# A change to a kernel

A Trainium2 kernel in raw Bass. Each change is traced through the code before it is run; then its result is given, and at the end why.

## The inputs

From the reference program:

~~~python
kernel_name = 'mk_adj_resnorm_d2_adj_r2_be4c98'
~~~

The reference program's inputs, by name, type and shape:

~~~text
x: float32 [64, 128, 512]
adj: float32 [128, 128]
L0_gnn_bias: float32 [128]
L1_gnn_W_lang: float32 [512, 512]
L1_gnn_W_grav: float32 [512, 512]
L1_gnn_W_V: float32 [512, 512]
L1_gnn_W_O: float32 [512, 512]
L1_gnn_gate_logit: float32 []
L1_gnn_log_sigma: float32 []
~~~

## The kernel

This version passes the check below. Parts that the changes do not touch are left out, as marked.

~~~python
from contextlib import ExitStack
import concourse.bass as bass
from concourse import mybir
F32 = mybir.dt.float32
F16 = mybir.dt.float16
BF16 = mybir.dt.bfloat16
I32 = mybir.dt.int32
ALU = mybir.AluOpType
ACT = mybir.ActivationFunctionType
AX = mybir.AxisListType
ABSMAX = bass.bass_isa.ReduceOp.absmax
P = 128
EXPONENT = 0x7F800000
def wait(eng, sem, value):
    if not isinstance(value, int) or value > 0:
        eng.wait_ge(sem, value)
def build(nc, x, adj, bias, wlT, wgT, wv, woT, gate, log_sigma, out):
    B, L, NODES = x.shape
    assert L == P and NODES % P == 0
    KB = NODES // P
    GB = 4
    NG = B // GB
    K_NEAR = max(int(NODES * 0.3), 1)
    ROUNDS = 2
    FIRST_GUESS, STEPS = 0.525, (0.2, 0.1, 0.05, 0.025)
    CB = 4
    NC = B // CB
    LG = P // CB
    CL = L // LG
    SLOTS = 6
    assert NG % 2 == 0 and NG >= 4 and NC % 2 == 0 and NC > SLOTS + 2
    N4 = GB * P
    X_HAT = 2.0 ** 12
    S_SCALE = 1.0 / (X_HAT * X_HAT * B)
    X_UP, W_UP, A_UP, H_UP, K_UP = 2.0 ** 13, 2.0 ** 14, 2.0 ** 12, 2.0 ** 8, 2.0 ** 14
    XW_DOWN, Z_DOWN, VO_DOWN, V_DOWN = 2.0 ** -17, 2.0 ** -16, 2.0 ** -22, 2.0 ** -16
    CROSS_DOWN = 2.0 ** -13
    ALPHA = 1.0 / (X_UP * W_UP * XW_DOWN * A_UP)
    Z_UNIT = 1.0 / (H_UP * W_UP * Z_DOWN)
    BETA = 1.0 / (H_UP * W_UP * W_UP * VO_DOWN * W_UP * V_DOWN * K_UP)
    TAKEN, SELF, PAD, ABOVE = -1e30, -2e30, -3e30, 1e20
    NORM_EPS, LN_EPS, ROW_EPS = 1e-12, 1e-5, 1e-8
# ... lines 43 to 45 left out
    with ExitStack() as ctx:
        def sb(name, shape, dt=F32):
            return ctx.enter_context(nc.sbuf_tensor(name, shape, dt))
        def sem(name):
            return ctx.enter_context(nc.semaphore(name))
        bank = [ctx.enter_context(nc.psum_tensor(f"bank{i}", [P, 512], F32)) for i in range(8)]
# ... lines 52 to 57 left out
        PARTS = 3
# ... lines 59 to 99 left out
        stats = sb("stats", [P, GB, 6])
        stats2 = sb("stats2", [P, GB, 6])
        mv = sb("mv", [P, GB, 2])
        mv2 = sb("mv2", [P, GB, 2])
        ln1 = sb("ln1", [P, 5, GB])
# ... lines 105 to 107 left out
        KIB = 1024
# ... lines 109 to 122 left out
        TILES = B * L // P
# ... lines 124 to 127 left out
        S = at(176 * KIB, [KB, NODES])
# ... lines 129 to 135 left out
        A = work[:, :, 0:NODES]
# ... lines 137 to 144 left out
        xg = at(0, [GB, NODES])
# ... lines 146 to 164 left out
        names = """consts_made picks_made const_steps small_in bias_in
            sq_ready ssum_ready nrm_ps nrm_in nrm_ready rinv_made rinv_ready spread_ps xn_ready xn_h_ready xn_l_ready gram_ps cross_out gram_full
            S_ready S_turned work_ready work_filled work_23_ready pick_steps need_ready most_ready var_ready deviation_ready more_steps0 more_steps1 rank_made A_ready stream_done
            w_in0 w_in1 w_in2 w_in3 magn_ready magn_x magn_all_ready magn_guarded magn_root scale_steps scale_ready
            adj_h_ready adj_l_ready w_scaled vo_out vo_magn_ready vo_magn_all vo_guarded vo_root vo_steps vo_up w_h_ready w_l_ready vo_ps vo_scaled
            deg_ps deg_steps deg_in deg_root dinv_ready dinv_ps d_ready an_h_ready an_l_ready an_f
            col_exp col_steps col_ready
            x_in x_scaled x_h_ready x_l_ready xw_ps xw_h_ready xw_l_ready mix_ps mixed y_ready stats_ready
            ln1_var ln1_log ln1_exp ln1_steps ln1_ready h_01_ready h_23_ready hT_ps hT_h_ready hT_l_ready
            zl_ps zl_h_ready zl_l_ready zg_ps zg_h_ready zg_l_ready
            gl_ps gg_ps gl_cross_ps gg_cross_ps gl_cross_out gg_cross_out nl_in nl_log nl_exp nl_steps r_ready dg_ready
            part_steps sq_parted rn_parted sq_rows_ps rn_rows_ps sq_rows_ready rn_rows_ready sq_ps rm_ps hk_ready e_ready graph_steps cf_steps cf_ready k_ready kg_ready cl_ready
            v_ps v_h_ready v_l_ready kT_ps kT_h_ready kT_l_ready out_ps y2_ready
            ln2_var ln2_log ln2_exp ln2_steps o_ready stored stats2_ready nl_steps2 stat1_steps stat2_steps""".split()
        s = {n: sem(n) for n in names}
        x_loaded = [sem(f"x_loaded{i}") for i in range(SLOTS)]
        def three(pe, dst, ah, al, bh, bl, start, stop):
            pe.matmul(dst, ah, bh, start=start, stop=False)
            pe.matmul(dst, ah, bl, start=False, stop=False)
            return pe.matmul(dst, al, bh, start=False, stop=stop)
        def h_rows(g, b):
            return s[("h_01_ready", "h_23_ready")[b // (GB // 2)]], g * (GB // 2) + (b % (GB // 2) + 1)
        def per_item(c):
            return c.unsqueeze(2).broadcast_to([P, GB, P])
        def for_items(m):
            return m.unsqueeze(1).broadcast_to([P, GB, P])
        block = ctx.enter_context(nc.Block())
        @block.sync
        def _(sp):
            for c in range(SLOTS):
                sp.dma_start(xc[c], x_chunk[c]).then_inc(x_loaded[c], 16)
            sp.dma_start(adj_sb[:], adj).then_inc(s["small_in"], 16)
            sp.dma_start(bias_c[:], bias).then_inc(s["small_in"], 16)
            sp.dma_start(gate_c[:], gate.broadcast_to([P, 1])).then_inc(s["small_in"], 16)
            sp.dma_start(ls_c[:], log_sigma.broadcast_to([P, 1])).then_inc(s["small_in"], 16)
            for c in range(SLOTS, NC):
                sp.wait_ge(s["xn_l_ready"], c - SLOTS + 1)
                sp.dma_start(xc[c % SLOTS], x_chunk[c]).then_inc(x_loaded[c % SLOTS], 16)
            sp.wait_ge(s["ssum_ready"], NC)
            sp.dma_start(w_raw[0], wlT.rearrange("(k p) e -> p k e", p=P)).then_inc(s["w_in0"], 16)
            sp.dma_start(w_raw[1], wgT.rearrange("(k p) e -> p k e", p=P)).then_inc(s["w_in1"], 16)
            sp.wait_ge(s["xn_l_ready"], NC)
            sp.dma_start(w_raw[2], wv.rearrange("(k p) e -> p k e", p=P)).then_inc(s["w_in2"], 16)
            sp.dma_start(w_raw[3], woT.rearrange("(k p) e -> p k e", p=P)).then_inc(s["w_in3"], 16)
            sp.wait_ge(s["gram_ps"], 4)
            sp.dma_start(xg, x_group[0]).then_inc(s["x_in"], 16)
            def load_x(g):
                sp.wait_ge(s["y_ready"], g * GB)
                sp.wait_ge(s["x_h_ready"], g)
                sp.wait_ge(s["x_l_ready"], g)
                sp.dma_start(xg, x_group[g]).then_inc(s["x_in"], 16)
            def store(g):
                sp.wait_ge(s["o_ready"], g * GB + GB)
                sp.dma_start(out_group[g], y2).then_inc(s["stored"], 16)
            load_x(1)
            load_x(2)
            with sp.Fori(0, NG - 3) as g:
                load_x(g + 3)
                store(g)
            store(NG - 3)
            store(NG - 2)
            for b in range(GB):
                sp.wait_ge(s["o_ready"], (NG - 1) * GB + (b + 1))
                sp.dma_start(out_group[NG - 1][:, b, :], y2[:, b, :]).then_inc(s["stored"], 16)
            sp.wait_ge(s["stored"], 16 * (NG - 1 + GB))
        @block.gpsimd
        def _(pool):
# ... lines 232 to 265 left out
            for c in range(NC):
                pool.wait_ge(s["xn_h_ready"], c + 1)
                o = slice(c * CL, (c + 1) * CL)
                pool.tensor_tensor(xn_l[:, o, :], xc[c % SLOTS], xn_h[:, o, :],
                                   ALU.subtract).then_inc(s["xn_l_ready"], 1)
            def weight_low(i, nth):
                pool.wait_ge(s["w_h_ready"], nth)
                raw, hi, lo = [(w_raw[0], wT_h[0], wT_l[0]), (w_raw[1], wT_h[1], wT_l[1]),
                               (w_raw[2], vo_h[0], vo_l[0]), (w_raw[3], vo_h[1], vo_l[1])][i]
                pool.tensor_tensor(lo, raw, hi, ALU.subtract).then_inc(s["w_l_ready"], 1)
            pool.wait_ge(s["need_ready"], 1)
            pool.partition_all_reduce(most[:], guess[:, 9, :], P, ABSMAX).then_inc(s["most_ready"], 1)
# ... lines 278 to 288 left out
            pool.wait_ge(s["adj_h_ready"], 2)
            pool.tensor_tensor(adj_l[:], adj_sb[:], adj_h[:], ALU.subtract).then_inc(s["adj_l_ready"], 1)
            pool.wait_ge(s["x_h_ready"], 1)
            pool.tensor_tensor(x_l, y, x_h, ALU.subtract).then_inc(s["x_l_ready"], 1)
            pool.wait_ge(s["vo_magn_ready"], 1)
            pool.partition_all_reduce(vo_magn[:, 1:2], vo_magn[:, 0:1], P, ABSMAX).then_inc(s["vo_magn_all"], 1)
            pool.wait_ge(s["vo_magn_all"], 1)
            pool.tensor_scalar(vo_magn[:, 1:2], vo_magn[:, 1:2], 1e-30, None, ALU.max).then_inc(s["vo_guarded"], 1)
            weight_low(0, 3)
            weight_low(1, 4)
            pool.wait_ge(s["w_h_ready"], 5)
            pool.tensor_tensor(wT_l[2], vo_raw, wT_h[2], ALU.subtract).then_inc(s["w_l_ready"], 1)
            def part(g, src, parts, used, steps, done):
                wait(pool, used, g)
                for i, (rest, less) in enumerate([(src, None), (part_rest[:, 0, :], src),
                                                  (part_rest[:, 1, :], part_rest[:, 0, :])]):
                    if i:
                        pool.wait_ge(steps[0], g * 8 + (steps[1] + 2 * i - 1))
                        pool.tensor_tensor(rest, less, parts[:, :, i - 1], ALU.subtract).then_inc(steps[0], 1)
                        pool.wait_ge(steps[0], g * 8 + (steps[1] + 2 * i))
                    pool.tensor_tensor(parts[:, :, i], rest, zero[:], ALU.add).then_inc(done if i == 2 else steps[0], 1)
            def graphs(g):
                pool.wait_ge(s["dg_ready"], g * 2 + 2)
                part(g, cf[:, 1, :], sq_parts, s["sq_rows_ps"], (s["part_steps"], 0), s["sq_parted"])
                pool.wait_ge(s["r_ready"], g + 1)
                pool.wait_ge(s["sq_parted"], g + 1)
                part(g, nl[:, 5, :], rn_parts, s["rn_rows_ps"], (s["part_steps"], 4), s["rn_parted"])
                pool.wait_ge(s["cf_ready"], g + 1)
                wait(pool, s["k_ready"], g)
                pool.tensor_tensor(k_g, a_g, per_item(cf[:, 7, :]), ALU.mult).then_inc(s["kg_ready"], 1)
            graphs(0)
            with pool.Fori(1, NG) as g:
                graphs(g)
        @block.tensor
        def _(pe):
            pe.wait_ge(s["consts_made"], 3)
            pe.wait_ge(s["picks_made"], 3)
            def item_sums(c, slot):
                pe.wait_ge(s["ssum_ready"], c + 1)
                wait(pe, s["nrm_in"], c)
                for k in range(KB):
                    mm = pe.matmul(bank[7][:, k * CB:(k + 1) * CB], ssum[slot][:, k * P:(k + 1) * P], item_of[:],
                                   start=True, stop=True)
                mm.then_inc(s["nrm_ps"], 1)
            def spread(c, slot):
                pe.wait_ge(s["rinv_ready"], c + 1)
                wait(pe, s["xn_ready"], c - 1)
                for k in range(KB):
                    mm = pe.transpose(bank[5 + slot][:, k * P:(k + 1) * P],
                                      rinv_rep[:, k, :], ident[:])
                mm.then_inc(s["spread_ps"], 1)
            def cross_product(r, xh, xl, start, stop):
                mine = slice(r * P, (r + 1) * P)
                pe.matmul(cross_ps[r], xh[:, mine], xl[:, mine], start=start, stop=stop, skip_group_check=True)
# ... lines 343 to 363 left out
            def finish_diagonal(r):
                pe.wait_ge(s["cross_out"], r + 1)
                pe.matmul(bank[r][:, 0:P], ident[:], cross[:, r, :], start=False, stop=False, skip_group_check=True)
                pe.matmul(bank[r][:, 0:P], cross[:, r, :], ident[:], start=False, stop=True,
                          skip_group_check=True).then_inc(s["gram_full"], 1)
            def turn(dst, i, j):
                return pe.transpose(dst, S[:, i, j * P:(j + 1) * P], ident[:])
            def rows_01(c, slot, first=False, last=False):
                if not isinstance(c, int) or c + 2 < NC:
                    spread(c + 2, slot)
                pe.wait_ge(s["xn_l_ready"], c + 1)
                gram(c, (0, 1), first=first, ts=range(0, CL // 2))
                if not isinstance(c, int) or c + 3 < NC:
                    item_sums(c + 3, 1 - slot)
                gram(c, (0, 1), last=last, ts=range(CL // 2, CL))
# ... lines 379 to 410 left out
            def project_x(g):
                pe.wait_ge(s["x_l_ready"], g + 1)
                for b in range(GB):
                    wait(pe, s["zl_l_ready"], g * GB - GB + (b + 1) if not isinstance(g, int) or g > 0 else 0)
                    for k in range(KB):
                        mm = three(pe, bank[b][:, k * P:(k + 1) * P],
                                   x_h[:, b, k * P:(k + 1) * P], x_l[:, b, k * P:(k + 1) * P],
                                   adj_h[:], adj_l[:], start=True, stop=True)
                    mm.then_inc(s["xw_ps"], 1)
            def mix_nodes(g):
                for b in range(GB):
                    pe.wait_ge(s["xw_l_ready"], g * GB + (b + 1))
                    wait(pe, s["zg_l_ready"], g * GB - GB + (b + 1) if not isinstance(g, int) or g > 0 else 0)
                    for k in range(KB):
                        if isinstance(g, int) and g == 0 and b == 0:
                            pe.wait_ge(s["an_l_ready"], k + 1)
                        mm = three(pe, bank[b][:], xw_h[:, b, k, :], xw_l[:, b, k, :],
                                   an_h[:, k, :], an_l[:, k, :], start=(k == 0), stop=(k == KB - 1))
                    mm.then_inc(s["mix_ps"], 1)
            h_bank = [bank[4], bank[5], bank[7], bank[3]]
            def turn_h(g, slot, b):
                pe.wait_ge(*h_rows(g, b))
                if b == 3 and not (isinstance(g, int) and g == 0):
                    pe.wait_ge(s["v_l_ready"], g * GB)
                for k in range(KB):
                    mm = pe.transpose(h_bank[b][:, k * P:(k + 1) * P], h[slot][:, b, k * P:(k + 1) * P], ident[:])
                mm.then_inc(s["hT_ps"], 1)
            def project_z(g, i, freed, done):
                for e in range(KB):
                    wait(pe, freed[0], freed[1] + (e + 1))
                    for k in range(KB):
                        mm = three(pe, bank[e][:], wT_h[i][:, k, e * P:(e + 1) * P], wT_l[i][:, k, e * P:(e + 1) * P],
                                   hT_h[:, k, :, :], hT_l[:, k, :, :], start=(k == 0), stop=(k == KB - 1))
                    mm.then_inc(done, 1)
            def inner_products(i, cross_bank, done):
                for b in range(GB):
                    for e in range(KB):
                        first, last = (b == 0 and e == 0), (b == GB - 1 and e == KB - 1)
                        pe.matmul(bank[4 + i][:, b * P:(b + 1) * P], z_h[i][:, e, b, :], z_h[i][:, e, b, :],
                                  start=first, stop=False)
                        mm = pe.matmul(cross_bank[:, b * P:(b + 1) * P], z_h[i][:, e, b, :], z_l[i][:, e, b, :],
                                       start=first, stop=last)
                mm.then_inc(done, 1)
            def add_cross(i, done):
                pe.matmul(bank[4 + i][:], ident_up[:], gram_cross[i], start=False, stop=False)
                for b in range(GB):
                    mm = pe.matmul(bank[4 + i][:, b * P:(b + 1) * P], gram_cross[i][:, b, :], ident_up[:],
                                   start=False, stop=(b == GB - 1))
                mm.then_inc(done, 1)
            def values(g, b, last_group, ks=range(KB)):
                if ks[0] == 0:
                    if last_group:
                        pe.wait_ge(s["zg_l_ready"], g * GB + (b + 1))
                    else:
                        pe.wait_ge(s["mixed"], g * GB + GB + (b + 1))
                for k in ks:
                    mm = three(pe, bank[b][:], hT_h[:, k, b, :], hT_l[:, k, b, :],
                               wT_h[2][:, k, :], wT_l[2][:, k, :], start=(k == 0), stop=(k == KB - 1))
                if ks[-1] == KB - 1:
                    mm.then_inc(s["v_ps"], 1)
            def part_rows(first, parts, done):
                pe.matmul(bank[6][0:GB * PARTS, first:first + P], parts[:].rearrange("p b i -> p (b i)"), ident_b[:],
                          start=True, stop=True).then_inc(done, 1)
            def along_rows(dst, rows, start, done):
                for b in range(GB):
                    mm = pe.matmul(dst[:, b * P:(b + 1) * P], pick_item[:, b, :], rows[:], start=(start and b == 0),
                                   stop=(b == GB - 1), skip_group_check=True)
                mm.then_inc(done, 1)
            def weighted(g, b):
                pe.wait_ge(s["v_l_ready"], g * GB + (b + 1))
                three(pe, bank[b][:], kT_h[:, b, :], kT_l[:, b, :], v_h[:, b, :], v_l[:, b, :],
                      start=True, stop=True).then_inc(s["out_ps"], 1)
            def body(g, slot, has_next):
                pe.wait_ge(s["hT_l_ready"], g * GB + GB)
                if isinstance(g, int) and g == 0:
                    project_z(g, 0, (s["mixed"], 0), s["zl_ps"])
                else:
                    project_z(g, 0, (s["y2_ready"], g * GB - GB), s["zl_ps"])
                if has_next:
                    project_x(g + 1)
                    project_z(g, 1, (s["xw_l_ready"], g * GB + GB), s["zg_ps"])
                    mix_nodes(g + 1)
                else:
                    project_z(g, 1, (s["zl_l_ready"], g * GB), s["zg_ps"])
                pe.wait_ge(s["zg_l_ready"], g * GB + GB)
                inner_products(1, bank[7], s["gg_cross_ps"])
                pe.wait_ge(s["w_l_ready"], 5)
                values(g, 0, not has_next, range(0, 1))
                pe.wait_ge(s["gg_cross_out"], g + 1)
                add_cross(1, s["gg_ps"])
                wait(pe, s["kT_l_ready"], g)
                inner_products(0, bank[6], s["gl_cross_ps"])
                values(g, 0, not has_next, range(1, 2))
                pe.wait_ge(s["gl_cross_out"], g + 1)
                add_cross(0, s["gl_ps"])
                pe.wait_ge(s["sq_parted"], g + 1)
                part_rows(0, sq_parts, s["sq_rows_ps"])
                values(g, 0, not has_next, range(2, KB))
                pe.wait_ge(s["sq_rows_ready"], g + 1)
                along_rows(bank[5], sq_rows, False, s["sq_ps"])
                values(g, 1, not has_next, range(0, KB // 2))
                pe.wait_ge(s["rn_parted"], g + 1)
                part_rows(P, rn_parts, s["rn_rows_ps"])
                values(g, 1, not has_next, range(KB // 2, KB))
                pe.wait_ge(s["rn_rows_ready"], g + 1)
                along_rows(bank[7], rn_rows, True, s["rm_ps"])
                values(g, 2, not has_next)
                values(g, 3, not has_next)
                pe.wait_ge(s["k_ready"], g + 1)
                for b in range(GB):
                    mm = pe.transpose(bank[6][:, b * P:(b + 1) * P], k_mix[:, b, :], ident[:])
                mm.then_inc(s["kT_ps"], 1)
                if has_next:
                    for b in range(GB):
                        turn_h(g + 1, 1 - slot, b)
                pe.wait_ge(s["kT_l_ready"], g + 1)
                for b in range(GB):
                    if b == GB - 1 and has_next:
                        pe.wait_ge(s["hT_l_ready"], g * GB + 2 * GB)
                    weighted(g, b)
            pe.wait_ge(s["vo_out"], KB)
# ... lines 532 to 558 left out
        def _(act):
            def square(c):
                act.wait_ge(x_loaded[c % SLOTS], 16 * (c // SLOTS + 1))
                wait(act, s["ssum_ready"], c - 1)
                act.activation(sq[c % 2], xc[c % SLOTS], ACT.Square).then_inc(s["sq_ready"], 1)
            def root(c):
                act.wait_ge(s["nrm_in"], c + 1)
                act.activation(sqn[:], sqn[:], ACT.Sqrt).then_inc(s["nrm_ready"], 1)
            def repeat(c):
                act.wait_ge(s["rinv_made"], c + 1)
                wait(act, s["spread_ps"], c)
                act.activation(rinv_rep[:].rearrange("p k (b g) -> p (k b) g", b=CB),
                               rinv[:].rearrange("p k b -> p (k b)").unsqueeze(2).broadcast_to([P, KB * CB, LG]),
                               ACT.Copy).then_inc(s["rinv_ready"], 1)
            def high(c):
                act.wait_ge(s["xn_ready"], c + 1)
                act.activation(xn_h[:, c * CL:(c + 1) * CL, :], xc[c % SLOTS], ACT.Copy).then_inc(s["xn_h_ready"], 1)
# ... lines 576 to 587 left out
            def s_out(dst, src):
                act.activation(dst, src, ACT.Copy, scale=S_SCALE).then_inc(s["S_ready"], 1)
            def cross_out(r):
                act.wait_ge(s["gram_ps"], r + 1)
                act.wait_ge(s["spread_ps"], NC)
                act.activation(cross[:, r, :], cross_ps[r], ACT.Copy).then_inc(s["cross_out"], 1)
# ... lines 594 to 599 left out
            def deviation(pair):
                act.wait_ge(s["var_ready"], pair + 1)
                act.activation(guess[:, 3, :], guess[:, 3, :], ACT.Sqrt).then_inc(s["deviation_ready"], 1)
# ... lines 603 to 618 left out
            def weight_high(i, nth):
                hi = [wT_h[0], wT_h[1], vo_h[0], vo_h[1]][i]
                act.activation(w_raw[i], w_raw[i], ACT.Copy, scale=up[:, i:i + 1]).then_inc(s["w_scaled"], 1)
                act.wait_ge(s["w_scaled"], nth)
                act.activation(hi, w_raw[i], ACT.Copy).then_inc(s["w_h_ready"], 1)
# ... lines 624 to 641 left out
            act.wait_ge(s["x_in"], 16)
            act.activation(y, xg, ACT.Copy, scale=up[:, 5:6]).then_inc(s["x_scaled"], 1)
            act.wait_ge(s["x_scaled"], 1)
            act.activation(x_h, y, ACT.Copy).then_inc(s["x_h_ready"], 1)
            def x_high(g):
                act.wait_ge(s["x_in"], g * 16 + 16)
                wait(act, s["xw_ps"], g * GB)
                act.activation(x_h, xg, ACT.Copy, scale=up[:, 5:6]).then_inc(s["x_h_ready"], 1)
            def xw_high(g):
                for b in range(GB):
                    act.wait_ge(s["xw_ps"], g * GB + (b + 1))
                    act.activation(xw_h[:, b, :, :], bank[b][:], ACT.Copy, scale=XW_DOWN).then_inc(s["xw_h_ready"], 1)
            def add_bias(g):
                for b in range(GB):
                    act.wait_ge(s["mix_ps"], g * GB + (b + 1))
                    if not isinstance(g, int) or g > 0:
                        act.wait_ge(*h_rows(g - 1, b))
                    act.activation(y[:, b, :], bank[b][:], ACT.Identity, scale=c1(ALPHA_C),
                                   bias=bias_c[:]).then_inc(s["mixed"], 1)
            def log_exp(g, t, ready, logged, done):
                act.wait_ge(ready, g + 1)
                act.activation(t[:, 1, :], t[:, 0, :], ACT.Ln).then_inc(logged, 1)
                act.wait_ge(logged, g + 1)
                act.activation(t[:, 2, :], t[:, 1, :], ACT.Exp, scale=-0.5).then_inc(done, 1)
# ... lines 666 to 682 left out
            act.wait_ge(s["small_in"], 64)
            act.activation(c1(T0), gate_c[:], ACT.Exp, scale=-1.0).then_inc(s["col_exp"], 1)
            act.activation(c1(T1), ls_c[:], ACT.Exp, scale=-2.0).then_inc(s["col_exp"], 1)
            act.wait_ge(s["d_ready"], 1)
            add_bias(0)
            log_exp(0, ln1, s["ln1_var"], s["ln1_log"], s["ln1_exp"])
            def second_half(g, slot):
                act.wait_ge(s["ln1_ready"], g + 1)
                for b in range(GB // 2, GB):
                    act.activation(h[slot][:, b, :], y[:, b, :], ACT.Identity, scale=ln1[:, 3, b:b + 1],
                                   bias=ln1[:, 4, b:b + 1]).then_inc(s["h_23_ready"], 1)
            def hT_high(g, b):
                act.wait_ge(s["hT_ps"], g * GB + (b + 1))
                act.activation(hT_h[:, :, b, :], bank[(4, 5, 7, 3)[b]][:].rearrange("p (k n) -> p k n", k=KB),
                               ACT.Copy, scale=H_UP).then_inc(s["hT_h_ready"], 1)
            def body(g, slot, has_next, has_second, has_previous):
                def z_high(i, ps, done, e):
                    act.wait_ge(ps, g * GB + (e + 1))
                    act.activation(z_h[i][:, e, :, :], bank[e][:].rearrange("p (b n) -> p b n", b=GB), ACT.Copy,
                                   scale=Z_DOWN).then_inc(done, 1)
                for e in range(KB):
                    z_high(0, s["zl_ps"], s["zl_h_ready"], e)
                    if e == 1 and has_previous:
                        log_exp(g - 1, ln2, s["ln2_var"], s["ln2_log"], s["ln2_exp"])
                if has_next:
                    xw_high(g + 1)
                for e in range(KB):
# ... lines 710 to 712 left out
                def cross_out(i, ps, cross_bank, done):
                    act.wait_ge(ps, g + 1)
                    act.activation(gram_cross[i], cross_bank[:].rearrange("p (b n) -> p b n", b=GB), ACT.Copy,
                                   scale=CROSS_DOWN).then_inc(done, 1)
# ... lines 717 to 720 left out
                act.wait_ge(s["sq_rows_ps"], g + 1)
                wait(act, s["sq_ps"], g)
                act.activation(sq_rows[:], bank[6][0:GB * PARTS, 0:P], ACT.Copy,
                               scale=-0.5).then_inc(s["sq_rows_ready"], 1)
                log_exp(g, nl, s["nl_in"], s["nl_log"], s["nl_exp"])
                def v_high(b):
                    act.wait_ge(s["v_ps"], g * GB + (b + 1))
                    act.activation(v_h[:, b, :], bank[b][:], ACT.Copy, scale=V_DOWN).then_inc(s["v_h_ready"], 1)
                act.wait_ge(s["sq_ps"], g + 1)
                act.wait_ge(s["hk_ready"], g + 1)
                wait(act, s["graph_steps"], g * 4)
                for b in range(GB):
                    ex = act.activation(e_g[:, b, :], bank[5][:, b * P:(b + 1) * P], ACT.Exp,
                                        scale=c1(KAPPA), bias=cf[:, 0, b:b + 1])
                ex.then_inc(s["e_ready"], 1)
                act.wait_ge(s["rn_rows_ps"], g + 1)
                wait(act, s["rm_ps"], g)
                act.activation(rn_rows[:], bank[6][0:GB * PARTS, P:2 * P], ACT.Copy).then_inc(s["rn_rows_ready"], 1)
                v_high(0)
                v_high(1)
                if has_next:
                    second_half(g + 1, 1 - slot)
                v_high(2)
                v_high(3)
                act.wait_ge(s["kT_ps"], g + 1)
                act.activation(kT_h, bank[6][:].rearrange("p (b n) -> p b n", b=GB), ACT.Copy,
                               scale=K_UP).then_inc(s["kT_h_ready"], 1)
                if has_next:
                    for b in range(GB):
                        hT_high(g + 1, b)
                if has_second:
                    x_high(g + 2)
            second_half(0, 0)
            for b in range(GB):
                hT_high(0, b)
            act.wait_ge(s["vo_up"], 1)
            act.activation(vo_raw, vo_raw, ACT.Copy, scale=vo_scale[:, 3:4]).then_inc(s["vo_scaled"], 1)
            act.wait_ge(s["vo_scaled"], 1)
            act.activation(wT_h[2], vo_raw, ACT.Copy).then_inc(s["w_h_ready"], 1)
            x_high(1)
            body(0, 0, True, True, False)
            with act.Fori(0, NG // 2 - 2) as j:
                for t in (1, 2):
                    body(j * 2 + t, t % 2, True, True, True)
            body(NG - 3, (NG - 3) % 2, True, True, True)
            body(NG - 2, (NG - 2) % 2, True, False, True)
            body(NG - 1, (NG - 1) % 2, False, False, True)
            log_exp(NG - 1, ln2, s["ln2_var"], s["ln2_log"], s["ln2_exp"])
        @block.vector
        def _(dve):
            def sum_squares(c):
                dve.wait_ge(s["sq_ready"], c + 1)
                wait(dve, s["nrm_ps"], c - 1)
                dve.tensor_reduce(ssum[c % 2], sq[c % 2].rearrange("p l n -> p n l"), AX.X,
                                  ALU.add).then_inc(s["ssum_ready"], 1)
            def squared_norms(c):
                dve.wait_ge(s["nrm_ps"], c + 1)
                wait(dve, s["rinv_made"], c)
                dve.tensor_scalar(sqn[:].rearrange("p k b -> p (k b)"), bank[7][:, 0:KB * CB], NORM_EPS * NORM_EPS,
                                  0.0, ALU.max, ALU.max, accum_out=chunk_max[:, c:c + 1]).then_inc(s["nrm_in"], 1)
            def inverse_norms(c):
                dve.wait_ge(s["nrm_ready"], c + 1)
                wait(dve, s["rinv_ready"], c)
                dve.reciprocal(rinv[:], sqn[:]).then_inc(s["rinv_made"], 1)
            def normalise(c):
                dve.wait_ge(s["spread_ps"], c + 1)
                dve.wait_ge(s["sq_ready"], c + 1)
                dve.scalar_tensor_tensor(xc[c % SLOTS], xc[c % SLOTS], X_HAT,
                                         bank[5 + c % 2][:].unsqueeze(1).broadcast_to([P, CL, NODES]),
                                         ALU.mult, ALU.mult).then_inc(s["xn_ready"], 1)
# ... lines 791 to 807 left out
            def fill_work(r, done):
                dve.wait_ge(s["S_ready"], done)
                dve.tensor_copy(work[:, r, 0:NODES], S[:, r, :]).then_inc(s["work_ready"], 1)
                dve.wait_ge(s["work_ready"], 1 + 2 * r + 1)
                dve.tensor_tensor(work[:, r, r * P:(r + 1) * P], work[:, r, r * P:(r + 1) * P], self_mark[:],
                                  ALU.add).then_inc(s["work_ready"], 1)
            def x_low(g):
                dve.wait_ge(s["x_h_ready"], g + 1)
                dve.scalar_tensor_tensor(x_l, xg, up[:, 5:6], x_h, ALU.mult,
                                         ALU.subtract).then_inc(s["x_l_ready"], 1)
            def xw_low(g):
                for b in range(GB):
                    dve.wait_ge(s["xw_h_ready"], g * GB + (b + 1))
                    dve.scalar_tensor_tensor(xw_l[:, b, :, :], bank[b][:].rearrange("p (k n) -> p k n", k=KB),
                                             XW_DOWN, xw_h[:, b, :, :], ALU.mult,
                                             ALU.subtract).then_inc(s["xw_l_ready"], 1)
            MEAN, D, VAR, DEV, T, HIGH, COUNT, U, V, NEED, LEFT = range(11)
            def pick(pair, n, between=lambda: None):
# ... lines 826 to 834 left out
                for t in range(2):
                    dve.bn_stats(row_stats[:, t, :], S[:, r0 + t, :]).then_inc(ps, 1)
                n += 2
                dve.wait_ge(ps, n)
# ... lines 839 to 957 left out
            def keep(pair, picked):
                for t in range(2):
                    r = 2 * pair + t
                    dve.wait_ge(s["pick_steps"], picked)
                    dve.scalar_tensor_tensor(A[:, r, :], work[:, r, 0:NODES], TAKEN, S[:, r, :],
                                             ALU.is_equal, ALU.mult).then_inc(s["A_ready"], 1)
# ... lines 964 to 967 left out
            def scales():
                dve.wait_ge(s["magn_root"], 1)
                dve.tensor_scalar(pw[:].bitcast(I32), magn_all[:].bitcast(I32), EXPONENT, None,
                                  ALU.bitwise_and).then_inc(ss, 1)
                dve.wait_ge(ss, 1)
                dve.reciprocal(ipw[:], pw[:]).then_inc(ss, 1)
                dve.wait_ge(ss, 2)
                dve.tensor_scalar(up[:, 0:5], ipw[:, 0:5], W_UP, None, ALU.mult).then_inc(s["scale_ready"], 1)
                dve.tensor_scalar(up[:, 5:6], ipw[:, 5:6], X_UP, None, ALU.mult).then_inc(s["scale_ready"], 1)
# ... lines 977 to 1019 left out
            for i in range(KB):
                dve.scalar_tensor_tensor(A[:, i, :], A[:, i, :], dinv_col[:, i:i + 1], bank[6][:], ALU.mult,
                                         ALU.mult).then_inc(s["an_f"], 1)
                if i:
                    dve.wait_ge(s["an_h_ready"], i)
                    dve.tensor_tensor(an_l[:, i - 1, :], A[:, i - 1, :], an_h[:, i - 1, :],
                                      ALU.subtract).then_inc(s["an_l_ready"], 1)
            dve.wait_ge(s["an_h_ready"], KB)
            dve.tensor_tensor(an_l[:, KB - 1, :], A[:, KB - 1, :], an_h[:, KB - 1, :],
                              ALU.subtract).then_inc(s["an_l_ready"], 1)
            cs = s["col_steps"]
            dve.scalar_tensor_tensor(c1(ALPHA_C), c1(D_POW), ALPHA, c1(D_POW), ALU.mult, ALU.mult).then_inc(cs, 1)
# ... lines 1032 to 1049 left out
            def newton(g, t, exped, steps, dst, per):
                dve.wait_ge(exped, g + 1)
                dve.scalar_tensor_tensor(t[:, 3, :], t[:, 0, :], -0.5, t[:, 2, :], ALU.mult, ALU.mult).then_inc(steps, 1)
                dve.wait_ge(steps, g * per + 1)
                dve.tensor_tensor(t[:, 4, :], t[:, 3, :], t[:, 2, :], ALU.mult).then_inc(steps, 1)
                dve.wait_ge(steps, g * per + 2)
                return dve.scalar_tensor_tensor(dst, t[:, 4, :], 1.5, t[:, 2, :], ALU.add, ALU.mult)
            def moments(g, st, m, var, ready, ln):
                dve.wait_ge(s["consts_made"], 4)
                dve.wait_ge(ready, g * GB + GB)
                for b in range(GB):
                    ag = dve.bn_aggr(m[:, b, :], st[:, b, :])
                ag.then_inc(s["stats_ready"] if m is mv else s["stats2_ready"], 1)
                dve.wait_ge(s["stats_ready"] if m is mv else s["stats2_ready"], g + 1)
                dve.tensor_scalar(ln[:, 0, :], m[:, :, 1], LN_EPS, None, ALU.add).then_inc(var, 1)
            def residual(g):
                for b in range(GB):
                    dve.wait_ge(s["mixed"], g * GB + (b + 1))
                    dve.tensor_tensor(y[:, b, :], y[:, b, :], xg[:, b, :], ALU.add).then_inc(s["y_ready"], 1)
                    if b:
                        dve.wait_ge(s["y_ready"], g * GB + b)
                        dve.bn_stats(stats[:, b - 1, :], y[:, b - 1, :]).then_inc(s["stat1_steps"], 1)
                dve.wait_ge(s["y_ready"], g * GB + GB)
                dve.bn_stats(stats[:, GB - 1, :], y[:, GB - 1, :]).then_inc(s["stat1_steps"], 1)
                moments(g, stats, mv, s["ln1_var"], s["stat1_steps"], ln1)
            def first_norm(g, slot):
                newton(g, ln1, s["ln1_exp"], s["ln1_steps"], ln1[:, 3, :], 3).then_inc(s["ln1_steps"], 1)
                dve.wait_ge(s["ln1_steps"], g * 3 + 3)
                dve.scalar_tensor_tensor(ln1[:, 4, :], mv[:, :, 0], -1.0, ln1[:, 3, :], ALU.mult,
                                         ALU.mult).then_inc(s["ln1_ready"], 1)
                for b in range(GB // 2):
                    dve.tensor_scalar(h[slot][:, b, :], y[:, b, :], mv[:, b, 0:1], ln1[:, 3, b:b + 1], ALU.subtract,
                                      ALU.mult).then_inc(s["h_01_ready"], 1)
            def second_norm(g):
                newton(g, ln2, s["ln2_exp"], s["ln2_steps"], ln2[:, 3, :], 3).then_inc(s["ln2_steps"], 1)
                dve.wait_ge(s["ln2_steps"], g * 3 + 3)
                for b in range(GB):
                    dve.tensor_scalar(y2[:, b, :], y2[:, b, :], mv2[:, b, 0:1], ln2[:, 3, b:b + 1], ALU.subtract,
                                      ALU.mult).then_inc(s["o_ready"], 1)
            def second_residual(g, slot, has_previous):
                if has_previous:
                    dve.wait_ge(s["stored"], g * 16)
                for b in range(GB):
                    dve.wait_ge(s["out_ps"], g * GB + (b + 1))
                    dve.scalar_tensor_tensor(y2[:, b, :], bank[b][:], c1(BETA_C), h[slot][:, b, :], ALU.mult,
                                             ALU.add).then_inc(s["y2_ready"], 1)
                    if b:
                        dve.wait_ge(s["y2_ready"], g * GB + b)
                        dve.bn_stats(stats2[:, b - 1, :], y2[:, b - 1, :]).then_inc(s["stat2_steps"], 1)
                dve.wait_ge(s["y2_ready"], g * GB + GB)
                dve.bn_stats(stats2[:, GB - 1, :], y2[:, GB - 1, :]).then_inc(s["stat2_steps"], 1)
                moments(g, stats2, mv2, s["ln2_var"], s["stat2_steps"], ln2)
            def hT_low(g, b):
                dve.wait_ge(s["hT_h_ready"], g * GB + (b + 1))
                dve.scalar_tensor_tensor(hT_l[:, :, b, :], bank[(4, 5, 7, 3)[b]][:].rearrange("p (k n) -> p k n", k=KB),
                                         H_UP, hT_h[:, :, b, :], ALU.mult,
                                         ALU.subtract).then_inc(s["hT_l_ready"], 1)
            def body(g, slot, has_next, has_second, has_previous):
                def z_low(i, hi, done, e):
                    dve.wait_ge(hi, g * GB + (e + 1))
                    dve.scalar_tensor_tensor(z_l[i][:, e, :, :], bank[e][:].rearrange("p (b n) -> p b n", b=GB),
                                             Z_DOWN, z_h[i][:, e, :, :], ALU.mult,
                                             ALU.subtract).then_inc(done, 1)
                for e in range(KB):
                    z_low(0, s["zl_h_ready"], s["zl_l_ready"], e)
                    if e == 1 and has_previous:
                        second_norm(g - 1)
                if has_next:
                    xw_low(g + 1)
                for e in range(KB):
                    z_low(1, s["zg_h_ready"], s["zg_l_ready"], e)
                if has_next:
                    residual(g + 1)
                gl = bank[4][:].rearrange("p (b n) -> p b n", b=GB)
                gg = bank[5][:].rearrange("p (b n) -> p b n", b=GB)
                gs = s["graph_steps"]
                dve.wait_ge(s["gg_ps"], g + 1)
                dve.tensor_tensor(diag_g, gg, for_items(ident[:]), ALU.mult).then_inc(s["dg_ready"], 1)
                dve.wait_ge(s["dg_ready"], g * 2 + 1)
                dve.tensor_reduce(cf[:, 1, :], diag_g, AX.X, ALU.add).then_inc(s["dg_ready"], 1)
                dve.wait_ge(s["dg_ready"], g * 2 + 2)
                dve.tensor_scalar(cf[:, 0, :], cf[:, 1, :], c1(HK), None, ALU.mult).then_inc(s["hk_ready"], 1)
                dve.wait_ge(s["gl_ps"], g + 1)
                dve.tensor_tensor(diag_l, gl, for_items(ident[:]), ALU.mult).then_inc(s["nl_steps"], 1)
                dve.wait_ge(s["nl_steps"], g * 2 + 1)
                dve.tensor_reduce(nl[:, 5, :], diag_l, AX.X, ALU.add).then_inc(s["nl_steps"], 1)
                dve.wait_ge(s["nl_steps"], g * 2 + 2)
                dve.tensor_scalar(nl[:, 0, :], nl[:, 5, :], 1e-18, None, ALU.max).then_inc(s["nl_in"], 1)
                dve.scalar_tensor_tensor(t_l, gl, 0.0, for_items(mask[:]), ALU.max, ALU.mult).then_inc(gs, 1)
                newton(g, nl, s["nl_exp"], s["nl_steps2"], nl[:, 3, :], 3).then_inc(s["nl_steps2"], 1)
                dve.wait_ge(s["nl_steps2"], g * 3 + 3)
                dve.tensor_scalar(nl[:, 5, :], nl[:, 3, :], c1(CAP_C), None, ALU.min).then_inc(s["r_ready"], 1)
                def v_low(b):
                    dve.wait_ge(s["v_h_ready"], g * GB + (b + 1))
                    dve.scalar_tensor_tensor(v_l[:, b, :], bank[b][:], V_DOWN, v_h[:, b, :], ALU.mult,
                                             ALU.subtract).then_inc(s["v_l_ready"], 1)
                if has_next:
                    first_norm(g + 1, 1 - slot)
                fs = s["cf_steps"]
                dve.wait_ge(s["e_ready"], g + 1)
                dve.scalar_tensor_tensor(a_g, e_g, 1.0, for_items(mask[:]), ALU.min, ALU.mult).then_inc(gs, 1)
                dve.wait_ge(gs, g * 4 + 2)
                dve.tensor_reduce(cf[:, 6, :], a_g, AX.X, ALU.add).then_inc(gs, 1)
                dve.wait_ge(gs, g * 4 + 3)
# ... lines 1154 to 1182 left out
                dve.scalar_tensor_tensor(kT_l, bank[6][:].rearrange("p (b n) -> p b n", b=GB), K_UP, kT_h, ALU.mult,
                                         ALU.subtract).then_inc(s["kT_l_ready"], 1)
                if has_next:
                    for b in range(GB):
                        hT_low(g + 1, b)
                second_residual(g, slot, has_previous)
                if has_second:
                    x_low(g + 2)
            residual(0)
            first_norm(0, 0)
            for b in range(GB):
                hT_low(0, b)
            x_low(1)
            body(0, 0, True, True, False)
            with dve.Fori(0, NG // 2 - 2) as j:
                for t in (1, 2):
                    body(j * 2 + t, t % 2, True, True, True)
            body(NG - 3, (NG - 3) % 2, True, True, True)
            body(NG - 2, (NG - 2) % 2, True, False, True)
            body(NG - 1, (NG - 1) % 2, False, False, True)
            second_norm(NG - 1)
def kernel(**inputs):
    import numpy as np
    import concourse.bacc as bacc
    from concourse.bass_utils import run_bass_kernel_spmd as run
    f = {n: np.asarray(a) for n, a in inputs.items()}
    arrays = {
        "x": np.ascontiguousarray(f["x"]),
# ... lines 1211 to 1220 left out
    args = [nc.dram_tensor(f"in_{n}", a.shape, mybir.dt.from_np(a.dtype), kind="ExternalInput").ap()
            for n, a in arrays.items()]
    res = nc.dram_tensor("out_dram", arrays["x"].shape, F32, kind="ExternalOutput").ap()
# ... lines 1224 to 1227 left out
~~~

## The check

Each version is built for the chip and then run in the instruction-level simulator with its race detector on. The run must end, and the outputs must be finite and agree with the reference within bounds. A version can fail by a data race, a semaphore race, a deadlock, NaN or inf, wrong values, a read of memory that it has not written, or a refusal by the build. The simulator fills memory that was never written with NaN and refuses most reads of bytes that still belong to an earlier tile.

## Change 1, to the kernel above

~~~diff
--- before.py
+++ after.py
@@ -170,7 +170,7 @@
             deg_ps deg_steps deg_in deg_root dinv_ready dinv_ps d_ready an_h_ready an_l_ready an_f
             col_exp col_steps col_ready
             x_in x_scaled x_h_ready x_l_ready xw_ps xw_h_ready xw_l_ready mix_ps mixed y_ready stats_ready
-            ln1_var ln1_log ln1_exp ln1_steps ln1_ready h_01_ready h_23_ready hT_ps hT_h_ready hT_l_ready
+            ln1_var ln1_log ln1_exp ln1_steps ln1_ready h_ready hT_ps hT_h_ready hT_l_ready
             zl_ps zl_h_ready zl_l_ready zg_ps zg_h_ready zg_l_ready
             gl_ps gg_ps gl_cross_ps gg_cross_ps gl_cross_out gg_cross_out nl_in nl_log nl_exp nl_steps r_ready dg_ready
             part_steps sq_parted rn_parted sq_rows_ps rn_rows_ps sq_rows_ready rn_rows_ready sq_ps rm_ps hk_ready e_ready graph_steps cf_steps cf_ready k_ready kg_ready cl_ready
@@ -182,8 +182,6 @@
             pe.matmul(dst, ah, bh, start=start, stop=False)
             pe.matmul(dst, ah, bl, start=False, stop=False)
             return pe.matmul(dst, al, bh, start=False, stop=stop)
-        def h_rows(g, b):
-            return s[("h_01_ready", "h_23_ready")[b // (GB // 2)]], g * (GB // 2) + (b % (GB // 2) + 1)
         def per_item(c):
             return c.unsqueeze(2).broadcast_to([P, GB, P])
         def for_items(m):
@@ -316,9 +314,17 @@
                 pool.wait_ge(s["cf_ready"], g + 1)
                 wait(pool, s["k_ready"], g)
                 pool.tensor_tensor(k_g, a_g, per_item(cf[:, 7, :]), ALU.mult).then_inc(s["kg_ready"], 1)
+            def residual(g):
+                for b in range(GB):
+                    pool.wait_ge(s["mixed"], g * GB + (b + 1))
+                    pool.tensor_tensor(y[:, b, :], y[:, b, :], xg[:, b, :], ALU.add).then_inc(s["y_ready"], 1)
+            residual(0)
+            residual(1)
             graphs(0)
-            with pool.Fori(1, NG) as g:
+            with pool.Fori(1, NG - 1) as g:
+                residual(g + 1)
                 graphs(g)
+            graphs(NG - 1)
         @block.tensor
         def _(pe):
             pe.wait_ge(s["consts_made"], 3)
@@ -429,7 +435,7 @@
                     mm.then_inc(s["mix_ps"], 1)
             h_bank = [bank[4], bank[5], bank[7], bank[3]]
             def turn_h(g, slot, b):
-                pe.wait_ge(*h_rows(g, b))
+                pe.wait_ge(s["h_ready"], g * GB + (b + 1))
                 if b == 3 and not (isinstance(g, int) and g == 0):
                     pe.wait_ge(s["v_l_ready"], g * GB)
                 for k in range(KB):
@@ -503,18 +509,20 @@
                 values(g, 0, not has_next, range(1, 2))
                 pe.wait_ge(s["gl_cross_out"], g + 1)
                 add_cross(0, s["gl_ps"])
+                values(g, 0, not has_next, range(2, 3))
                 pe.wait_ge(s["sq_parted"], g + 1)
                 part_rows(0, sq_parts, s["sq_rows_ps"])
-                values(g, 0, not has_next, range(2, KB))
+                values(g, 0, not has_next, range(3, KB))
                 pe.wait_ge(s["sq_rows_ready"], g + 1)
                 along_rows(bank[5], sq_rows, False, s["sq_ps"])
-                values(g, 1, not has_next, range(0, KB // 2))
+                values(g, 1, not has_next)
+                values(g, 2, not has_next, range(0, 1))
                 pe.wait_ge(s["rn_parted"], g + 1)
                 part_rows(P, rn_parts, s["rn_rows_ps"])
-                values(g, 1, not has_next, range(KB // 2, KB))
+                values(g, 2, not has_next, range(1, 2))
                 pe.wait_ge(s["rn_rows_ready"], g + 1)
                 along_rows(bank[7], rn_rows, True, s["rm_ps"])
-                values(g, 2, not has_next)
+                values(g, 2, not has_next, range(2, KB))
                 values(g, 3, not has_next)
                 pe.wait_ge(s["k_ready"], g + 1)
                 for b in range(GB):
@@ -654,8 +662,7 @@
             def add_bias(g):
                 for b in range(GB):
                     act.wait_ge(s["mix_ps"], g * GB + (b + 1))
-                    if not isinstance(g, int) or g > 0:
-                        act.wait_ge(*h_rows(g - 1, b))
+                    wait(act, s["h_ready"], g * GB - GB + (b + 1) if not isinstance(g, int) or g > 0 else 0)
                     act.activation(y[:, b, :], bank[b][:], ACT.Identity, scale=c1(ALPHA_C),
                                    bias=bias_c[:]).then_inc(s["mixed"], 1)
             def log_exp(g, t, ready, logged, done):
@@ -686,11 +693,11 @@
             act.wait_ge(s["d_ready"], 1)
             add_bias(0)
             log_exp(0, ln1, s["ln1_var"], s["ln1_log"], s["ln1_exp"])
-            def second_half(g, slot):
+            def first_norm(g, slot, items):
                 act.wait_ge(s["ln1_ready"], g + 1)
-                for b in range(GB // 2, GB):
+                for b in items:
                     act.activation(h[slot][:, b, :], y[:, b, :], ACT.Identity, scale=ln1[:, 3, b:b + 1],
-                                   bias=ln1[:, 4, b:b + 1]).then_inc(s["h_23_ready"], 1)
+                                   bias=ln1[:, 4, b:b + 1]).then_inc(s["h_ready"], 1)
             def hT_high(g, b):
                 act.wait_ge(s["hT_ps"], g * GB + (b + 1))
                 act.activation(hT_h[:, :, b, :], bank[(4, 5, 7, 3)[b]][:].rearrange("p (k n) -> p k n", k=KB),
@@ -733,13 +740,15 @@
                     ex = act.activation(e_g[:, b, :], bank[5][:, b * P:(b + 1) * P], ACT.Exp,
                                         scale=c1(KAPPA), bias=cf[:, 0, b:b + 1])
                 ex.then_inc(s["e_ready"], 1)
+                if has_next:
+                    first_norm(g + 1, 1 - slot, range(0, GB // 2))
                 act.wait_ge(s["rn_rows_ps"], g + 1)
                 wait(act, s["rm_ps"], g)
                 act.activation(rn_rows[:], bank[6][0:GB * PARTS, P:2 * P], ACT.Copy).then_inc(s["rn_rows_ready"], 1)
                 v_high(0)
                 v_high(1)
                 if has_next:
-                    second_half(g + 1, 1 - slot)
+                    first_norm(g + 1, 1 - slot, range(GB // 2, GB))
                 v_high(2)
                 v_high(3)
                 act.wait_ge(s["kT_ps"], g + 1)
@@ -750,7 +759,7 @@
                         hT_high(g + 1, b)
                 if has_second:
                     x_high(g + 2)
-            second_half(0, 0)
+            first_norm(0, 0, range(GB))
             for b in range(GB):
                 hT_high(0, b)
             act.wait_ge(s["vo_up"], 1)
@@ -1062,24 +1071,16 @@
                 ag.then_inc(s["stats_ready"] if m is mv else s["stats2_ready"], 1)
                 dve.wait_ge(s["stats_ready"] if m is mv else s["stats2_ready"], g + 1)
                 dve.tensor_scalar(ln[:, 0, :], m[:, :, 1], LN_EPS, None, ALU.add).then_inc(var, 1)
-            def residual(g):
-                for b in range(GB):
-                    dve.wait_ge(s["mixed"], g * GB + (b + 1))
-                    dve.tensor_tensor(y[:, b, :], y[:, b, :], xg[:, b, :], ALU.add).then_inc(s["y_ready"], 1)
-                    if b:
-                        dve.wait_ge(s["y_ready"], g * GB + b)
-                        dve.bn_stats(stats[:, b - 1, :], y[:, b - 1, :]).then_inc(s["stat1_steps"], 1)
-                dve.wait_ge(s["y_ready"], g * GB + GB)
-                dve.bn_stats(stats[:, GB - 1, :], y[:, GB - 1, :]).then_inc(s["stat1_steps"], 1)
+            def row_stats_1(g):
+                for b in range(GB):
+                    dve.wait_ge(s["y_ready"], g * GB + (b + 1))
+                    dve.bn_stats(stats[:, b, :], y[:, b, :]).then_inc(s["stat1_steps"], 1)
                 moments(g, stats, mv, s["ln1_var"], s["stat1_steps"], ln1)
-            def first_norm(g, slot):
+            def first_factors(g):
                 newton(g, ln1, s["ln1_exp"], s["ln1_steps"], ln1[:, 3, :], 3).then_inc(s["ln1_steps"], 1)
                 dve.wait_ge(s["ln1_steps"], g * 3 + 3)
                 dve.scalar_tensor_tensor(ln1[:, 4, :], mv[:, :, 0], -1.0, ln1[:, 3, :], ALU.mult,
                                          ALU.mult).then_inc(s["ln1_ready"], 1)
-                for b in range(GB // 2):
-                    dve.tensor_scalar(h[slot][:, b, :], y[:, b, :], mv[:, b, 0:1], ln1[:, 3, b:b + 1], ALU.subtract,
-                                      ALU.mult).then_inc(s["h_01_ready"], 1)
             def second_norm(g):
                 newton(g, ln2, s["ln2_exp"], s["ln2_steps"], ln2[:, 3, :], 3).then_inc(s["ln2_steps"], 1)
                 dve.wait_ge(s["ln2_steps"], g * 3 + 3)
@@ -1119,7 +1120,7 @@
                 for e in range(KB):
                     z_low(1, s["zg_h_ready"], s["zg_l_ready"], e)
                 if has_next:
-                    residual(g + 1)
+                    row_stats_1(g + 1)
                 gl = bank[4][:].rearrange("p (b n) -> p b n", b=GB)
                 gg = bank[5][:].rearrange("p (b n) -> p b n", b=GB)
                 gs = s["graph_steps"]
@@ -1129,6 +1130,8 @@
                 dve.tensor_reduce(cf[:, 1, :], diag_g, AX.X, ALU.add).then_inc(s["dg_ready"], 1)
                 dve.wait_ge(s["dg_ready"], g * 2 + 2)
                 dve.tensor_scalar(cf[:, 0, :], cf[:, 1, :], c1(HK), None, ALU.mult).then_inc(s["hk_ready"], 1)
+                if has_next:
+                    first_factors(g + 1)
                 dve.wait_ge(s["gl_ps"], g + 1)
                 dve.tensor_tensor(diag_l, gl, for_items(ident[:]), ALU.mult).then_inc(s["nl_steps"], 1)
                 dve.wait_ge(s["nl_steps"], g * 2 + 1)
@@ -1143,8 +1146,6 @@
                     dve.wait_ge(s["v_h_ready"], g * GB + (b + 1))
                     dve.scalar_tensor_tensor(v_l[:, b, :], bank[b][:], V_DOWN, v_h[:, b, :], ALU.mult,
                                              ALU.subtract).then_inc(s["v_l_ready"], 1)
-                if has_next:
-                    first_norm(g + 1, 1 - slot)
                 fs = s["cf_steps"]
                 dve.wait_ge(s["e_ready"], g + 1)
                 dve.scalar_tensor_tensor(a_g, e_g, 1.0, for_items(mask[:]), ALU.min, ALU.mult).then_inc(gs, 1)
@@ -1188,8 +1189,8 @@
                 second_residual(g, slot, has_previous)
                 if has_second:
                     x_low(g + 2)
-            residual(0)
-            first_norm(0, 0)
+            row_stats_1(0)
+            first_factors(0)
             for b in range(GB):
                 hT_low(0, b)
             x_low(1)
~~~

### Trace

1. The diff, in order.
- Names: `h_01_ready` and `h_23_ready` become one `h_ready`; `h_rows` goes.
- Pool: new `residual(g)` over `y`, `xg`, `mixed`, `y_ready`. Calls are `residual(0)`, `residual(1)`, `graphs(0)`, then a loop over 1..NG-2 of `residual(g + 1)`, `graphs(g)`, then `graphs(NG - 1)`.
- PE: `turn_h` waits on `h_ready`; the `values` pieces are redistributed around `part_rows` and `along_rows` (banks 0..2, 5, 6, 7).
- ACT: `add_bias` waits on `h_ready`; `second_half` becomes `first_norm(g, slot, items)`, called for items 0-1 after `e_ready`, for items 2-3 after `v_high(1)`, and for all four of group 0.
- DVE: `residual` becomes `row_stats_1` (no add), and `first_norm` becomes `first_factors` (no `h` write), moved before the `gl_ps` wait. The prologue calls change to match.

2. `h_ready` counts. ACT alone increments it: 4 for group 0, then 2 + 2 per group in item order. `turn_h(1, 1, 0)` waits for 5 and `turn_h(1, 1, 3)` for 8. `add_bias(1)` waits for 1..4, `add_bias(2)` for 5..8, and `add_bias(0)` has no wait. The counts agree with the items, and a single queue increments them.

3. Operands of the Pool add. `y` and `xg` are SBUF views, and GpSimd may do `tensor_tensor` there. Is `xg` loaded? For group 0, ACT passes `act.wait_ge(s["x_in"], 16)` before `add_bias(0)`, and `mixed` carries that order to Pool. For g = 1, `x_high(1)` waits for `x_in` 32 before `add_bias(1)`. Is `xg` overwritten too soon? `load_x(g)` waits for `y_ready` at g * 4, plus `x_h_ready` and `x_l_ready`. That closes it, since `y_ready` now marks Pool's last read.

4. `y` across engines. Pool writes `y[:, b, :]` and increments `y_ready`; DVE waits g * 4 + b + 1 before `bn_stats`. ACT reads `y` after `ln1_ready`, which follows those statistics. The next `add_bias` writes it after `h_ready` for the same item, also after the statistics. These accesses are ordered.

5. `ln1` and `mv` reuse. Can `first_factors(g + 1)` overwrite factors that ACT still reads for group g? `row_stats_1(g + 1)` needs all four `y_ready` counts, which need `mixed`, and that needs `h_ready` through g * 4 + 4. ACT has then finished all four reads. This closes.

6. `h` slots. `h[1 - slot]` in body g last held group g-1, whose last reader is `second_residual(g - 1)` on DVE. That routine waits for its own `y2_ready` before its last statistics, and DVE increments `ln1_ready` later. ACT waits for `ln1_ready` before writing, so this closes. Whether `h` overlays other early buffers lies in left-out lines.

7. PE pieces. Bank 0 receives k = 0, 1, 2, then `range(3, KB)`; bank 1 receives all k; bank 2 receives 0, 1, then `range(2, KB)`. `xw_h`'s use of one 512-wide bank as KB blocks of 128 gives KB = 4, so `range(3, 4)` is nonempty and `ks[-1] == 3` fires once per item. `v_ps` still gets one increment per item. Intervening matmuls use banks 5, 6 and 7, so the open groups in banks 0 and 2 keep their bits under the Trainium skill's PSUM page.

8. Steady-state DVE move. `first_factors(g + 1)` waits for `ln1_exp`. The ACT call that supplies it in the body is in left-out lines, apparently 710-712 or 717-720, ahead of the `sq_rows_ps` wait. The DVE increments of `dg_ready` and `hk_ready` precede `first_factors`, so Pool can start the parts. No cycle shows in the printed body lines.

9. Prologue, Pool queue. Does `residual(0)` come early enough? The unchanged Pool lines before the helper definitions are:
`weight_low(0, 3)`, `weight_low(1, 4)`, `pool.wait_ge(s["w_h_ready"], 5)`, then `pool.tensor_tensor(wT_l[2], vo_raw, wT_h[2], ALU.subtract)`.
`residual(0)` is called after all of them. Pool must therefore see `w_h_ready` = 5 before it issues the first add of `y`.

10. Who supplies the fifth count? `weight_high` increments once for each of the four raw weights; the nth arguments 3 and 4 for weights 0 and 1 fit counts 1 and 2 for the two others. The calls are left out. The fifth is the printed `act.activation(wT_h[2], vo_raw, ACT.Copy).then_inc(s["w_h_ready"], 1)`. A count of 5 before it would also let Pool read `wT_h[2]` unwritten in the passing code, so the counter stands at 4 until that line.

11. What stands before that ACT line? In order:
- `add_bias(0)`, giving `mixed` = 4.
- `log_exp(0, ln1, s["ln1_var"], ...)`, which waits for `ln1_var` >= 1.
- `first_norm(0, 0, range(GB))`, which waits for `ln1_ready` >= 1.
- `hT_high(0, b)`, four times.
- `act.wait_ge(s["vo_up"], 1)`, the scaling of `vo_raw`, and then the fifth increment.
ACT's stream is in program order, so it stops at the `ln1_var` wait if that never comes.

12. Who raises `ln1_var`? Only `moments(0, stats, mv, s["ln1_var"], ...)` at the end of `row_stats_1(0)`. That routine first executes `dve.wait_ge(s["y_ready"], 1)`. In the passing code DVE itself incremented `y_ready` after `mixed`, needing nothing from Pool's later stream. Now the only printed increment of `y_ready` is in Pool's `residual`, and the diff adds no other.

13. The cycle with values: Pool holds at `w_h_ready` >= 5 with the value 4. ACT holds at `ln1_var` >= 1 with 0. DVE holds at `y_ready` >= 1 with 0. `residual(0)` sits behind Pool's wait, so no queue can move. PE has done `mix_nodes(0)` and then starves on `h_ready` >= 1 in the first `turn_h`, or on later counts; SP's `load_x(1)` waits for `y_ready` >= 4. Neither can raise any of the three counters.

14. Could a left-out line break it? The left-out Pool ranges precede the printed wait, and the diff touches none of them. The left-out ACT lines could help only by raising `w_h_ready` to 5 before `wT_h[2]` exists, which step 10 excludes.

15. Weighing. The buffer reuse and the counts close in steps 2 to 7. The wait cycle of Pool, ACT and DVE in steps 9 to 13 depends on no timing and is met in the first group, before any output. The forecast is a hang in the prologue.

Verdict before the run: it deadlocks (chance of passing: 2 in 100).

### Result

The version deadlocked.

~~~text
DeadlockException: Deadlock detected!
simulate(): machine quiescent with 65 timeline(s) still parked — deadlock:
  core 0 I-1625: parked on SemWait { wait: SyncWait { sync_type: semaphore, id: 188, ant_name: Some("h_ready"), wait_mode: sem_ge_imm, wait_value: Some(1), wait_reg: None }, receive_overhead_ns: 29 }
  core 0 I-233: parked on SemWait {
~~~

## Trying a fix

Step 13 found this: the message's `h_ready` wait for 1 is PE's starved wait, and the cut text hides the other parked waits. The repair puts `residual(0)` ahead of Pool's `w_h_ready` wait for 5; `residual(1)` may stay behind it.

~~~diff
--- before.py
+++ after.py
@@ -295,4 +295,9 @@
             weight_low(0, 3)
             weight_low(1, 4)
+            def residual(g):
+                for b in range(GB):
+                    pool.wait_ge(s["mixed"], g * GB + (b + 1))
+                    pool.tensor_tensor(y[:, b, :], y[:, b, :], xg[:, b, :], ALU.add).then_inc(s["y_ready"], 1)
+            residual(0)
             pool.wait_ge(s["w_h_ready"], 5)
             pool.tensor_tensor(wT_l[2], vo_raw, wT_h[2], ALU.subtract).then_inc(s["w_l_ready"], 1)
@@ -315,9 +320,4 @@
                 wait(pool, s["k_ready"], g)
                 pool.tensor_tensor(k_g, a_g, per_item(cf[:, 7, :]), ALU.mult).then_inc(s["kg_ready"], 1)
-            def residual(g):
-                for b in range(GB):
-                    pool.wait_ge(s["mixed"], g * GB + (b + 1))
-                    pool.tensor_tensor(y[:, b, :], y[:, b, :], xg[:, b, :], ALU.add).then_inc(s["y_ready"], 1)
-            residual(0)
             residual(1)
             graphs(0)
~~~

The first four adds now need only `mixed` 1 to 4 and `w_h_ready` 4, which likely precedes `add_bias(0)`. DVE can then raise `ln1_var`, and ACT reaches the fifth `w_h_ready`. `residual(1)` needs `mixed` 5 to 8, which do not depend on `wT_l[2]`. All counts stay. The remaining risk is an overlay in left-out lines, or the place of the `ln1_exp` call in ACT's body; both look unlikely to fail. Chance of passing: 86 in 100.

The patched version passed the check.

The run confirms that `residual(0)` ahead of the wait for 5 removes the deadlock; the patched version was not run on a chip. The patch cures the fault and gives up no possible order: the `wT_l[2]` subtraction needs the fifth `w_h_ready`, which ACT raises only after `ln1_var`, and so after the first four adds. In the forecast, "need only" is false: Pool also passes earlier waits such as `vo_magn_all` >= 1. "Likely precedes `add_bias(0)`" was a guess at left-out ACT lines.

## Why change 1 failed

The deciding rule comes from the code: each queue meets its waits in program order, so a wait also holds back everything behind it. Before the change DVE did this add itself, so Pool's late wait for 5 harmed nothing. A chip would hang too (not run), because the Trainium skill's page on debugging hangs names unsatisfiable semaphore waits as a cause.

The trace in hindsight. The forecast was right, and by the real cause: steps 9 to 13 decided it, and step 13 also named the wait printed in the message.

Step 7 is false in "Intervening matmuls use banks 5, 6 and 7": `inner_products(0, bank[6], ...)` and `add_cross(0, ...)` also write `bank[4]`. Banks 0 and 2 are still not touched between their pieces.

Step 8 rested on left-out ACT lines, and step 10 inferred the four earlier counts. The pass of the patched version agrees with both, and shows that the redistributed `values` pieces pass in the simulator.

To carry over. When a producer moves to another engine's queue, list every wait already ahead of it there and trace each back. If one depends on the moved result, as `w_h_ready` 5 depends on `y_ready` 1 here, the first trip cannot start.
